# A change to a kernel

A Trainium2 kernel in raw Bass. Each change is traced through the code before it is run; then its result is given, and at the end why.

## The inputs

The reference program's inputs, by name, type and shape:

~~~text
x: float32 [16, 128, 128]
ctx_1024: float32 [16, 128, 128]
g_xattn: float32 [2]
g_ffn: float32 [2]
L0_xattn_w_q: float32 [128, 128]
L0_xattn_b_q: float32 [128]
L0_xattn_w_k: float32 [128, 128]
L0_xattn_b_k: float32 [128]
L0_xattn_w_v: float32 [128, 128]
L0_xattn_b_v: float32 [128]
L0_xattn_w_o: float32 [128, 128]
L0_xattn_b_o: float32 [128]
L0_ffn_gate_w: float32 [128, 64]
L0_ffn_shared_gate_w: float32 [128, 1]
L0_ffn_shared_gate_up_w: float32 [128, 512]
L0_ffn_shared_down_w: float32 [256, 128]
L0_ffn_expert_gate_up_w: float32 [64, 128, 128]
L0_ffn_expert_down_w: float32 [64, 64, 128]
L1_xattn_Wq: float32 [128, 128]
L1_xattn_bq: float32 [128]
L1_xattn_Wk: float32 [128, 128]
L1_xattn_bk: float32 [128]
L1_xattn_Wv: float32 [128, 128]
L1_xattn_bv: float32 [128]
L1_xattn_Wo: float32 [128, 128]
L1_xattn_bo: float32 [128]
L1_ffn_W: float32 [128, 128]
L1_ffn_b: float32 [128]
L1_ffn_V_r: float32 [128, 32]
L1_ffn_C: float32 [128, 32]
~~~

## The kernel

This version passes the check below. Parts that the changes do not touch are left out, as marked.

~~~python
from contextlib import ExitStack
import numpy as np
import concourse.bass as bass
from concourse import mybir
F32 = mybir.dt.float32
F16 = mybir.dt.float16
BF16 = mybir.dt.bfloat16
I32 = mybir.dt.int32
ALU = mybir.AluOpType
ACT = mybir.ActivationFunctionType
AXX = mybir.AxisListType.X
P = 128
NB = 16
D = 128
T = NB * P
HEADS, DH = 16, 8
G = 4
J = 4
SCALE = float(DH) ** -0.5
EXPERTS, TOPK, CAP = 64, 8, 64
# ... lines 21 to 23 left out
EG = 16
NG = EXPERTS // EG
DIG = 8
CH = NG * DIG
# ... lines 28 to 35 stand in the diff
    c[:, C_ID:C_ID + P] = np.eye(P)
# ... lines 37 to 50 stand in the diff
            return es.enter_context(nc.sbuf_tensor(name, shape, dt))
        def sem(name):
            return es.enter_context(nc.semaphore(name))
        bank = [es.enter_context(nc.psum_tensor(f"bank{i}", [P, 512], F32)) for i in range(8)]
        table = nc.dram_tensor("token_table", (T + 1, ROW), F32).ap()
# ... lines 56 to 75 stand in the diff
        negid_b = sb("negid_b", [P, P], BF16)
        tri_b = sb("tri_b", [P, P], BF16)
        ones_d = sb("ones_d", [P, G, 32])
        ident = CON[:, C_ID:C_ID + P]
# ... lines 80 to 87 stand in the diff
        KS = sb("KS", [P, 2, G, P], F16)
        VM = sb("VM", [P, 2, G, D])
        VM_p = VM[:, :, :, :].rearrange("p b g d -> p b (g d)")
        VM_blocks = [bass.AP(v.tensor, v.offset, [v.ap[0], [32, J], [D + DH, G], [1, DH]]) for v in (VM_p[:, 0, :], VM_p[:, 1, :])]
        NM = sb("NM", [P, G, J], BF16)
        E = STORE_B[:, :].rearrange("p (g n) -> p g n", g=G)
        RD = sb("RD", [P, D])
        CN = sb("CN", [P, 2, D])
        STATS = sb("STATS", [P, 2, 6])
        MV = sb("MV", [P, NB, 2])
        MV_now = sb("MV_now", [P, 2])
        RS3 = sb("RS3", [P, NB, 1])
        RS = RS3[:, :, 0]
        VE = sb("VE", [P, NB])
        NW = sb("NW", [P, 2, NB])
        TB = sb("TB", [P, NB, ROW])
        XNT = sb("XNT", [P, T])
        GW = sb("GW", [P, EXPERTS + 1])
        SGU = sb("SGU", [P, 2 * FS])
        SD = sb("SD", [P, 2, D])
        EGU = sb("EGU", [P, EXPERTS, 2 * FE])
        ED = sb("ED", [P, EXPERTS // 2, D])
        ROUTE = sb("ROUTE", [P, 4, NB, EXPERTS])
        LG = ROUTE[:, 0, :, :]
        LM = sb("LM", [P, NB, EXPERTS])
        MASK = sb("MASK", [P, NB, EXPERTS], BF16)
        POS = ROUTE[:, 1, :, :]
# ... lines 115 to 117 left out
        TOP = sb("TOP", [P, NB, 8])
        SUMS = sb("SUMS", [P, NB])
        SG = sb("SG", [P, NB])
        HOT = BIG[:, :].bitcast(F16).rearrange("p (w n e s) -> p w n e s", w=2, n=NB, s=DIG)
        GA = BIG[:, :].rearrange("p (c r) -> p c r", r=ROW)
# ... lines 123 to 135 left out
        HS = STORE_B[:, 1024:2048].rearrange("p (c n) -> p c n", c=2)
# ... lines 137 to 142 left out
        FVC = sb("FVC", [32, 2, D])
        zrow = sb("zrow", [1, ROW])
# ... lines 145 to 159 stand in the diff
        aggr_done, rs_step, rs_ready = sem("aggr_done"), sem("rs_step"), sem("rs_ready")
        zero_set, zero_st = sem("zero_set"), sem("zero_st")
        m_xn, m_tr, m_xt = sem("m_xn"), sem("m_tr"), sem("m_xt")
        m_lg, m_lgc, m_sub, m_exp, m_step, m_mask = (sem(n) for n in ("m_lg", "m_lgc", "m_sub", "m_exp", "m_step", "m_mask"))
        m_sg = sem("m_sg")
        m_pos, m_hot, m_ids, m_idx = sem("m_pos"), sem("m_hot"), sem("m_ids"), sem("m_idx")
        m_tab, m_tabw = sem("m_tab"), sem("m_tabw")
        g_in = [sem(f"g_in{g}") for g in range(NG)]
        g_tr, g_xt, g_up, g_tanh, g_h1, g_act, g_dn, g_yt, g_bk, g_ys, g_wd, g_own = (
            sem(n) for n in ("g_tr", "g_xt", "g_up", "g_tanh", "g_h1", "g_act", "g_dn", "g_yt", "g_bk", "g_ys", "g_wd", "g_own"))
        y_st = sem("y_st")
        h_mm, h_tanh, h_h1, h_act, h_dn, h_sh, h_x = (sem(n) for n in ("h_mm", "h_tanh", "h_h1", "h_act", "h_dn", "h_sh", "h_x"))
        p_in = [sem(f"p_in{i}") for i in range(4)]
        p_sum, p_x, p_st, p_mv = sem("p_sum"), sem("p_x"), sem("p_st"), sem("p_mv")
        f_w, f_wf, f_xn, f_tr, f_xt, f_mm, f_x = (sem(n) for n in ("f_w", "f_wf", "f_xn", "f_tr", "f_xt", "f_mm", "f_x"))
        f_st = [sem("f_st0"), sem("f_st1")]
        x_v = x.rearrange("(n p) d -> p n d", p=P)
        ctx_v = ctx.rearrange("(n p) d -> n p d", p=P)
# ... lines 178 to 180 left out
        def wait(eng, semaphore, value):
            if isinstance(value, int) and value <= 0:
                return
            eng.wait_ge(semaphore, value)
        def over_batches(eng, layer, step):
            def pair(i, last):
                for p in range(2):
                    step(i, p, NB * layer + 2 * i + p, last)
# ... lines 189 to 191 left out
            pair(NB // 2 - 1, True)
        block = es.enter_context(nc.Block())
# ... lines 194 to 200 stand in the diff
                b = i * 2 + p
                sp.dma_start(CXB[:, p, :], ctx_v[b, :, :]).then_inc(cx_in[p], 16)
            for p in range(2):
# ... lines 204 to 212 stand in the diff
            sp.dma_start(EGU[:, :, :], egu.rearrange("e h f -> h e f")).then_inc(ld_moe, 16)
            sp.dma_start(ED[:, :, :], edown.rearrange("(k u) i h -> (u i) k h", u=2)).then_inc(ld_moe, 16)
            sp.wait_ge(zero_set, 2)
            for n in range(4):
                sp.dma_start(parts_z[:, n * 4096:(n + 1) * 4096], ZERO).then_inc(zero_st, 16)
            sp.dma_start(table[0:1, :], zrow[:, :]).then_inc(zero_st, 16)
            with sp.Fori(1, NB // 2) as i:
                for p in range(2):
                    ctx_tile(i, p, i * 2 + p, False)
            sp.wait_ge(m_tab, 1)
            sp.dma_start(table[1:T + 1, :].rearrange("(n p) r -> p n r", p=P), TB[:, :, :]).then_inc(m_tabw, 16)
            for p in range(2):
                ctx_tile(0, p, NB + p, False)
            sp.wait_ge(y_st, 16 * CH)
            for n in range(NB):
                wait(sp, p_sum, n - 3)
                sp.dma_start(PART[:, n % 4, :], parts_v[n, :, :]).then_inc(p_in[n % 4], 16)
            with sp.Fori(1, NB // 2) as i:
                for p in range(2):
                    ctx_tile(i, p, i * 2 + (NB + p), False)
            for m in range(4):
                sp.wait_ge(f_x, m + 1)
                sp.dma_start(out_v[m], OT[:, m % 2, :, :]).then_inc(f_st[m % 2], 16)
            for s in f_st:
                sp.wait_ge(s, 32)
# ... lines 238 to 252 stand in the diff
            for g in range(NG):
                pool.wait_ge(m_idx, 1)
# ... lines 255 to 264 left out
                                            YS[:, c, :], None, bounds_check=T * TOPK - 1,
                                            oob_is_err=False).then_inc(y_st, 16)
# ... lines 267 to 308 stand in the diff
                                   start=True, stop=True)
                mm.then_inc(max_mm, 1)
            def scores(p, g, B):
                wait(pe, exp_done, B * 4 + (g - 1))
                t = bank[2 + g % 2]
                pe.matmul(t[:, :], KS[:, p, g, :], QM[:, p, g, :, :], start=True, stop=False)
                wait(pe, max_got, B * 4 + (g + 1))
                for j in range(J):
                    mm = pe.matmul(t[:, j * P:(j + 1) * P], NM[:, g, j:j + 1].to_broadcast([P, P]), negid_b[:, :],
                                   start=False, stop=(j == J - 1))
                mm.then_inc(score_mm, 1)
            def weighted(p, g, B):
                if g == 0:
                    wait(pe, ctx_done, B - 1)
                    wait(pe, v_done, B + 1)
                wait(pe, exp_done, B * 4 + (g + 1))
                acc = bank[5 + p]
                for j in range(J):
                    pe.matmul(acc[32 * j:32 * j + 32, 0:P], VM[:, p, g, 32 * j:32 * j + 32],
                              E[:, g, j * P:(j + 1) * P], start=(g == 0), stop=(g == G - 1), skip_group_check=True)
                for j in range(J):
                    mm = pe.matmul(acc[32 * j:32 * j + 32, P:2 * P], ones_d[:, g, :], E[:, g, j * P:(j + 1) * P],
                                   start=False, stop=(g == G - 1), skip_group_check=True)
                mm.then_inc(pv_mm, 1)
# ... lines 333 to 358 stand in the diff
                def step(i, p, B, last):
                    q = 1 - p
                    end = last and p == 1
                    first = isinstance(i, int) and i == 0 and p == 0
                    for g in range(G):
                        if g < 2:
                            max_pass(p, g + 2, B)
                        elif not end:
# ... lines 367 to 369 left out
                        elif not end:
                            scores(q, 0, B + 1)
                        if g > 0:
# ... lines 373 to 388 stand in the diff
                                o_project(layer, q, B - 1, x_done, B - 1)
                        if layer == 0 and first and g == 0:
                            pe.wait_ge(bias_set, 3)
                over_batches(pe, layer, step)
                weighted(1, G - 1, B0 + NB - 1)
                o_project(layer, 1, B0 + NB - 1, x_done, B0 + NB - 1)
            attention(0)
            for m in range(4):
                pe.wait_ge(m_xn, m + 1)
                pe.wait_ge(x_done, NB)
                for n in range(4):
                    mm = pe.transpose(bank[m][:, n * P:(n + 1) * P], TB[:, 4 * m + n, 0:D], ident)
                mm.then_inc(m_tr, 1)
            pe.wait_ge(ld_moe, 80)
            for m in range(4):
                pe.wait_ge(m_xt, m + 1)
                for n in range(4):
                    t = 4 * m + n
                    mm = pe.matmul(bank[4 + m][:, n * 65:(n + 1) * 65], XNT[:, t * P:(t + 1) * P], GW[:, :],
                                   start=True, stop=True)
                mm.then_inc(m_lg, 1)
# ... lines 410 to 418 left out
            def shared_down(m):
# ... lines 420 to 422 left out
                for n in range(4):
                    for c in range(2):
                        mm = pe.matmul(bank[4][:, n * P:(n + 1) * P], HS[:, c, n * P:(n + 1) * P], SD[:, c, :],
# ... lines 426 to 429 left out
            for h in range(2):
                pe.matmul(bank[6 + h][:, :], tri_b[:, :], MASK[:, 8 * h:8 * h + 8, :], start=True, stop=False)
                for t in range(8 * h + 7):
                    lo = max(8 * h, t + 1)
                    n = 8 * h + 8 - lo
                    mm = pe.matmul(bank[6 + h][:, (lo - 8 * h) * 64:512], ones_b[:, :],
# ... lines 436 to 438 left out
            for t in range(NB):
                pe.wait_ge(m_hot, t + 1)
                for g in range(NG):
                    mm = pe.matmul(bank[5][:, g * P:(g + 1) * P], HOT[:, 0, t, EG * g:EG * g + EG, :],
# ... lines 443 to 448 left out
            def expert_in(g):
                pe.wait_ge(g_in[g], 16 * DIG)
                for h in range(2):
# ... lines 452 to 455 left out
                    for s in range(4):
                        mm = pe.transpose(bank[h][:, s * P:(s + 1) * P], GA[:, g * DIG + 4 * h + s, 0:D], ident)
                    mm.then_inc(g_tr, 1)
            def expert_up(g):
# ... lines 460 to 462 left out
                for k in range(EG // 2):
                    for w in range(2):
                        for u in range(2):
                            e = 2 * k + u
                            mm = pe.matmul(bank[2 + w][64 * u:64 * u + 64, k * CAP:(k + 1) * CAP],
# ... lines 468 to 470 left out
            def expert_down(g):
# ... lines 472 to 477 left out
                for u in range(2):
                    o = bank[4 + u][:, :].rearrange("p (s k a) -> p s k a", s=DIG, k=EG // 2)
                    for k in range(EG // 2):
                        mm = pe.matmul(o[:, :, k, :], ED[64 * u:64 * u + 64, g * (EG // 2) + k, :],
# ... lines 482 to 484 left out
            def expert_back(g):
                pe.wait_ge(g_yt, g + 1)
                for h in range(2):
# ... lines 488 to 491 left out
                    for s in range(4):
                        mm = pe.transpose(bank[6 + h][:, s * P:(s + 1) * P],
                                          YT[:, 4 * h + s, :, :, :].rearrange("p k u a -> p (k u a)"), ident)
                    mm.then_inc(g_bk, 1)
# ... lines 496 to 503 left out
            for m in range(4):
# ... lines 505 to 507 left out
                pe.wait_ge(x_done, 2 * NB)
                for n in range(4):
                    mm = pe.transpose(bank[m % 2][:, n * P:(n + 1) * P], TB[:, 4 * m + n, 0:D], ident)
                mm.then_inc(f_tr, 1)
                pe.wait_ge(f_xt, m + 1)
                if m >= 2:
                    pe.wait_ge(f_x, m - 1)
                for n in range(4):
# ... lines 516 to 560 stand in the diff
                act.activation(E[:, g, :], bank[2 + g % 2][:, :], ACT.Exp, scale=SCALE).then_inc(exp_done, 1)
# ... lines 562 to 590 stand in the diff
                act.wait_ge(m_tr, m + 1)
                act.activation(XNT[:, m * 512:(m + 1) * 512], bank[m][:, :], ACT.Copy).then_inc(m_xt, 1)
            act.wait_ge(m_sub, 1)
            act.activation(LM[:, :, :], LM[:, :, :], ACT.Exp).then_inc(m_exp, 1)
            act.activation(SG[:, :], SG[:, :], ACT.Tanh, scale=0.5).then_inc(m_exp, 1)
            for m in range(4):
                for c in range(2):
# ... lines 598 to 600 left out
                    act.activation(TS_[:, c, :], bank[c][:, :], ACT.Tanh, scale=0.5).then_inc(h_tanh, 1)
            for g in range(NG):
                for h in range(2):
# ... lines 604 to 606 left out
                    act.activation(XG[:, g % 2, 4 * h:4 * h + 4, :], bank[h][:, :].rearrange("p (s n) -> p s n", s=4),
                                   ACT.Copy).then_inc(g_xt, 1)
# ... lines 609 to 611 left out
                act.activation(TG[:, :], bank[2][:, :], ACT.Tanh, scale=0.5).then_inc(g_tanh, 1)
# ... lines 613 to 615 left out
                for u in range(2):
                    act.activation(YT[:, :, :, u, :], bank[4 + u][:, :].rearrange("p (s k a) -> p s k a", s=DIG, a=DIG),
                                   ACT.Copy).then_inc(g_own, 1)
# ... lines 619 to 621 left out
            for m in range(4):
                act.wait_ge(f_tr, m + 1)
                act.activation(XNT[:, m * 512:(m + 1) * 512], bank[m % 2][:, :], ACT.Copy).then_inc(f_xt, 1)
        @block.vector
        def _(dve):
            steps_taken = [0]
            def rsqrt_of_variances(lo, hi):
                def link(ins):
                    steps_taken[0] += 1
                    ins.then_inc(rs_step, 1)
                    dve.wait_ge(rs_step, steps_taken[0])
                c = slice(lo, hi)
                link(dve.tensor_scalar(VE[:, c], MV[:, c, 1], EPS, None, ALU.add))
                link(dve.tensor_scalar(RS[:, c].bitcast(I32), VE[:, c].bitcast(I32), -0.5, RSQRT_SEED, ALU.mult, ALU.add))
                for n in range(3):
# ... lines 637 to 639 left out
                    ins = dve.scalar_tensor_tensor(out=RS[:, c], in0=NW[:, 1, c], scalar=1.5, in1=RS[:, c],
                                                   op0=ALU.add, op1=ALU.mult)
                    if n < 2:
                        link(ins)
                ins.then_inc(rs_ready, 1)
            def normalised(i, p, B):
                wait(dve, tr_mm, B - 1)
# ... lines 647 to 660 stand in the diff
                if n >= 2:
                    dve.wait_ge(mv_done, n - 1)
# ... lines 663 to 665 left out
                if n == 3:
# ... lines 667 to 669 left out
                    for p in range(2):
                        normalised(0, p, p)
# ... lines 672 to 677 stand in the diff
            def output_biases():
                dve.wait_ge(bias_mm, 1)
                dve.wait_ge(ld_b, 32)
                dve.tensor_tensor(WF[:, :], bank[6][:, 2 * D:3 * D], FWT[:, :], ALU.add).then_inc(bias_set, 1)
# ... lines 682 to 719 stand in the diff
                dve.reciprocal(RD[:, :], bank[5 + p][:, D:2 * D]).then_inc(recip_done, 1)
            def normalise_context(p, B):
                wait(dve, recip_done, B + 1)
                wait(dve, o_mm, B - 1)
                dve.tensor_tensor(CN[:, p, :], bank[5 + p][:, 0:D], RD[:, :], ALU.mult).then_inc(ctx_done, 1)
            def residual(layer, i, p, B):
                wait(dve, o_mm, B + 1)
                b = i * 2 + p
                dve.scalar_tensor_tensor(out=X[:, b, :], in0=bank[7][:, 0:D], scalar=TH[:, layer:layer + 1],
                                         in1=X[:, b, :], op0=ALU.mult, op1=ALU.add).then_inc(x_done, 1)
            def before_statistics(layer, B):
                wait(dve, x_done, B + 1)
                wait(dve, mv_done, B + (NB + NB * layer - 1))
            def before_mean_variance(layer, B):
                wait(dve, stat_done, B + (NB + NB * layer + 1))
                wait(dve, mv_done, B + (NB + NB * layer))
            def statistics(layer, i, p, B):
                dve.bn_stats(STATS[:, p, :], X[:, i * 2 + p, :]).then_inc(stat_done, 1)
            def mean_variance(layer, i, p, B):
                dve.bn_aggr(MV_now[:, :], STATS[:, p, :]).then_inc(aggr_done, 1)
            def keep_mean_variance(layer, i, p, B):
                wait(dve, aggr_done, B + 1)
                dve.tensor_copy(MV[:, i * 2 + p, :], MV_now[:, :]).then_inc(mv_done, 1)
            def attention(layer):
                B0 = NB * layer
# ... lines 745 to 801 stand in the diff
                dve.wait_ge(mv_done, NB * (2 * layer + 2))
            attention(0)
            rsqrt_of_variances(0, NB)
            dve.wait_ge(rs_ready, 3)
            for t in range(NB):
                ins = dve.tensor_scalar(TB[:, t, 0:D], X[:, t, :], MV[:, t, 0:1], RS[:, t:t + 1], ALU.subtract, ALU.mult)
                if t % 4 == 3:
                    ins.then_inc(m_xn, 1)
            step_n = [0]
            def link(ins):
                step_n[0] += 1
                ins.then_inc(m_step, 1)
# ... lines 814 to 820 left out
            for t in range(NB):
                ins = dve.max(TOP[:, t, :], LG[:, t, :])
            link(ins)
            for t in range(NB):
                ins = dve.match_replace(POS[:, t, :], TOP[:, t, :], LG[:, t, :], -3.0e38)
            dve.tensor_tensor(LM[:, :, :], LG[:, :, :], TOP[:, :, 0:1].to_broadcast([P, NB, EXPERTS]),
                              ALU.subtract).then_inc(m_sub, 1)
# ... lines 828 to 838 left out
            for h in range(2):
                ins = dve.tensor_copy(POS[:, 8 * h:8 * h + 8, :].rearrange("p n e -> p (n e)"), bank[6 + h][:, :])
# ... lines 841 to 918 left out
            for n in range(NB):
                dve.wait_ge(p_in[n % 4], 16 * (n // 4 + 1))
                dve.tensor_reduce(ysum[:, n % 2, :], PART[:, n % 4, :].rearrange("p (k d) -> p d k", k=TOPK), AXX,
                                  ALU.add).then_inc(p_sum, 1)
                dve.wait_ge(p_sum, n + 1)
                dve.scalar_tensor_tensor(out=X[:, n, :], in0=ysum[:, n % 2, :], scalar=TH[:, 2:3], in1=X[:, n, :],
                                         op0=ALU.mult, op1=ALU.add).then_inc(p_x, 1)
# ... lines 926 to 935 left out
            for t in range(NB):
                ins = dve.tensor_scalar(TB[:, t, 0:D], X[:, t, :], MV[:, t, 0:1], RS[:, t:t + 1], ALU.subtract, ALU.mult)
                if t % 4 == 3:
                    ins.then_inc(f_xn, 1)
            for m in range(4):
# ... lines 941 to 943 left out
                dve.scalar_tensor_tensor(out=OT[:, m % 2, :, :].rearrange("p n d -> p (n d)"), in0=bank[2 + m % 2][:, :],
                                         scalar=TH[:, 3:4], in1=X[:, 4 * m:4 * m + 4, :].rearrange("p n d -> p (n d)"),
                                         op0=ALU.mult, op1=ALU.add).then_inc(f_x, 1)
def kernel(x, ctx_1024, g_xattn, g_ffn, L0_xattn_w_q, L0_xattn_b_q, L0_xattn_w_k, L0_xattn_b_k, L0_xattn_w_v,
           L0_xattn_b_v, L0_xattn_w_o, L0_xattn_b_o, L0_ffn_gate_w, L0_ffn_shared_gate_w, L0_ffn_shared_gate_up_w,
           L0_ffn_shared_down_w, L0_ffn_expert_gate_up_w, L0_ffn_expert_down_w, L1_xattn_Wq, L1_xattn_bq,
           L1_xattn_Wk, L1_xattn_bk, L1_xattn_Wv, L1_xattn_bv, L1_xattn_Wo, L1_xattn_bo, L1_ffn_W, L1_ffn_b,
# ... lines 951 to 958 stand in the diff
              (a(L1_xattn_Wq).T, a(L1_xattn_Wk).T, a(L1_xattn_Wv).T, a(L1_xattn_Wo).T, a(L1_xattn_bq), a(L1_xattn_bk),
               a(L1_xattn_bv), a(L1_xattn_bo))]
    data = {
# ... lines 962 to 973 stand in the diff
        "sdown": a(L0_ffn_shared_down_w),
        "egu": a(L0_ffn_expert_gate_up_w),
        "edown": a(L0_ffn_expert_down_w),
# ... lines 977 to 982 left out
    for name, v in data.items():
        v = np.ascontiguousarray(v)
# ... lines 985 to 987 left out
    program(nc, out=out, **aps)
    r = run_bass_kernel_spmd(nc, [arrays], core_ids=[0])
    return r.results[0]["out_0"].reshape(NB, P, D)
~~~

## The check

Each version is built for the chip and then run in the instruction-level simulator with its race detector on. The run must end, and the outputs must be finite and agree with the reference within bounds. A version can fail by a data race, a semaphore race, a deadlock, NaN or inf, wrong values, a read of memory that it has not written, or a refusal by the build. The simulator fills memory that was never written with NaN and refuses most reads of bytes that still belong to an earlier tile.

## Change 1, to the kernel above

~~~diff
--- before.py
+++ after.py
@@ -28,8 +28,8 @@
 ROW = 256
 EPS = 1e-5
 RSQRT_SEED = float(0x5F3759DF)
-C_ID, C_TRI, C_QUAD, C_KLO, C_QLO, C_SPLIT, C_OWN, C_DIG, C_TOK, C_TOK8 = 0, 128, 256, 260, 261, 262, 265, 281, 289, 305
-NCONST = 321
+C_ID, C_TRI, C_QUAD, C_OWN, C_DIG, C_TOK, C_TOK8 = 0, 128, 256, 260, 276, 284, 300
+NCONST = 316
 def shape_constants():
     c = np.zeros((P, NCONST), np.float32)
     p = np.arange(P)
@@ -37,14 +37,12 @@
     c[:, C_TRI:C_TRI + P] = p[:, None] < p[None, :]
     for j in range(J):
         c[:, C_QUAD + j] = p // 32 == j
-    c[:, C_KLO] = (p % 32) // 8 >= 2
-    c[:, C_QLO] = (p // 8) % 2 == 1
     c[:, C_OWN:C_OWN + EG] = p[:, None] // DIG == np.arange(EG)[None, :]
     c[:, C_DIG:C_DIG + DIG] = np.arange(DIG)
     c[:, C_TOK:C_TOK + NB] = p[:, None] + P * np.arange(NB)[None, :] + 1
     c[:, C_TOK8:C_TOK8 + NB] = TOPK * (p[:, None] + P * np.arange(NB)[None, :])
     return c
-def program(nc, x, ctx, consts, wrep, wv, wo, brep, brow, bvcol, gates, gate_w, sgu, sdown, egu, edown,
+def program(nc, x, ctx, consts, wqkvo, bcol, brow, gates, gate_w, sgu, sdown, egu, edown,
             ffn_wt, ffn_vt, ffn_ct, out):
     with ExitStack() as es:
         def sb(name, shape, dt=F32):
@@ -56,20 +54,14 @@
         parts = nc.dram_tensor("expert_parts", (T * TOPK, D), F32).ap()
         X = sb("X", [P, NB, D])
         CON = sb("CON", [P, NCONST])
-        WREP = sb("WREP", [P, 2, 2, 512])
-        WV = sb("WV", [P, 2, D])
-        WO = sb("WO", [P, 2, D])
+        W = sb("W", [P, 2, 4, D])
+        BC = sb("BC", [P, 2, 3])
         NBO = 3 * D
-        NBR = 2 * 2 * 512 + NBO
         BIG = sb("BIG", [P, 8192])
         BR = BIG[:, 0:NBO]
         BR_rest = BIG[:, NBO:2 * NBO]
         BR_part = BIG[:, 2 * NBO:3 * NBO].bitcast(BF16).rearrange("p (k n) -> p k n", k=2)
-        BQK = sb("BQK", [P, 16])
-        BQ_rest = sb("BQ_rest", [P, 16])
-        BQ3 = sb("BQ3", [P, 3, 16], BF16)
-        B3 = sb("B3", [P, NBR], BF16)
-        BVC = sb("BVC", [P, 2])
+        B3 = sb("B3", [P, NBO], BF16)
         GT = sb("GT", [P, 4])
         TH = sb("TH", [P, 4])
         ones_b = sb("ones_b", [P, P], BF16)
@@ -80,8 +72,9 @@
         CXB = sb("CXB", [P, 2, D])
         XN = sb("XN", [P, 2, D])
         XC = sb("XC", [P, 2, 2 * D])
-        LO = sb("LO", [P, 2, 512], F16)
-        QS = sb("QS", [P, 1, 512], F16)
+        HL = sb("HL", [P, 2, 2, P], F16)
+        SEL = sb("SEL", [P, 2, 2, G, P], F16)
+        QS = sb("QS", [P, 512], F16)
         STORE_A = sb("STORE_A", [P, 2048])
         STORE_B = sb("STORE_B", [P, 2048])
         QM = STORE_A[:, :].bitcast(F16).rearrange("p (b g j q) -> p b g j q", b=2, g=G, j=J)
@@ -145,15 +138,15 @@
         OT = EGU[:, 0:8, :].rearrange("p (b n) d -> p b n d", b=2)
         ld_con, ld_w, ld_b, ld_moe, ld_ffn = (sem(n) for n in ("ld_con", "ld_w", "ld_b", "ld_moe", "ld_ffn"))
         ld_x = [sem(f"ld_x{m}") for m in range(4)]
-        ld_w0, ld_w1, ld_bqk, bqk_set, bqk_in = (sem(n) for n in ("ld_w0", "ld_w1", "ld_bqk", "bqk_set", "bqk_in"))
+        ld_w0, sel_zero, sel_set = sem("ld_w0"), sem("sel_zero"), sem("sel_set")
         cx_in = [sem("cx_in0"), sem("cx_in1")]
         const_set, dve_set, bias_mm, bias_set = sem("const_set"), sem("dve_set"), sem("bias_mm"), sem("bias_set")
         gates_done = sem("gates_done")
         max_mm, max_got, score_mm, exp_done, pv_mm = (sem(n) for n in ("max_mm", "max_got", "score_mm", "exp_done", "pv_mm"))
         xn_done, tr_mm, xc_done = sem("xn_done"), sem("tr_mm"), sem("xc_done")
-        q_mm, q_low, q_split = sem("q_mm"), sem("q_low"), sem("q_split")
-        q_masked, q_masked3 = sem("q_masked"), sem("q_masked3")
-        k_mm, k_low, k_split = sem("k_mm"), sem("k_low"), sem("k_split")
+        qk_mm, hi_done, split_done = sem("qk_mm"), sem("hi_done"), sem("split_done")
+        qs_mm, q_stacked, q_masked = sem("qs_mm"), sem("q_stacked"), sem("q_masked")
+        ks_mm, k_stacked = sem("ks_mm"), sem("k_stacked")
         v_mm, v_done = sem("v_mm"), sem("v_done")
         recip_done, ctx_done, o_mm, x_done, stat_done, mv_done = (
             sem(n) for n in ("recip_done", "ctx_done", "o_mm", "x_done", "stat_done", "mv_done"))
@@ -194,7 +187,6 @@
         @block.sync
         def _(sp):
             sp.dma_start(X[:, 0:4, :], x_v[:, 0:4, :]).then_inc(ld_x[0], 16)
-            sp.dma_start(BQK[:, :], brep.rearrange("(p c) -> p c", p=P)).then_inc(ld_bqk, 16)
             sp.dma_start(CON[:, :], consts).then_inc(ld_con, 16)
             def ctx_tile(i, p, B, last):
                 wait(sp, tr_mm, B - 1)
@@ -204,9 +196,9 @@
                 ctx_tile(0, p, p, False)
             for m in range(1, 4):
                 sp.dma_start(X[:, 4 * m:4 * m + 4, :], x_v[:, 4 * m:4 * m + 4, :]).then_inc(ld_x[m], 16)
-            sp.wait_ge(bqk_set, 2)
-            for k in range(3):
-                sp.dma_start(B3[32 * k:32 * k + 1, 0:2048], BQ3[:, k, :]).then_inc(bqk_in, 16)
+            sp.wait_ge(ld_w, 16)
+            sp.wait_ge(ld_ffn, 48)
+            sp.wait_ge(ld_b, 32)
             sp.dma_start(GW[:, :], gate_w).then_inc(ld_moe, 16)
             sp.dma_start(SGU[:, :], sgu).then_inc(ld_moe, 16)
             sp.dma_start(SD[:, :, :], sdown.rearrange("(c p) d -> p c d", p=P)).then_inc(ld_moe, 16)
@@ -238,15 +230,16 @@
         @block.gpsimd
         def _(pool):
             pool.memset(ones_b[:, :], 1.0).then_inc(const_set, 1)
-            pool.memset(B3[:, :], 0.0).then_inc(bqk_set, 1)
+            pool.memset(SEL[:, :, :, :, :], 0.0).then_inc(sel_zero, 1)
             pool.memset(ones_d[:, :, :], 0.0).then_inc(const_set, 1)
             pool.wait_ge(const_set, 2)
             for g in range(G):
                 pool.memset(ones_d[:, g, g * DH:(g + 1) * DH], 1.0).then_inc(const_set, 1)
             pool.memset(VM[:, :, :, :], 0.0).then_inc(const_set, 1)
+            pool.memset(B3[:, :], 0.0).then_inc(const_set, 1)
             pool.memset(zrow[:, :], float(T * TOPK)).then_inc(const_set, 1)
             pool.memset(ZERO, 0.0).then_inc(zero_set, 1)
-            pool.wait_ge(const_set, 8)
+            pool.wait_ge(const_set, 9)
             pool.memset(zrow[:, 0:D + EXPERTS], 0.0).then_inc(zero_set, 1)
             pool.wait_ge(zero_st, 80)
             pool.wait_ge(m_tabw, 16)
@@ -267,42 +260,44 @@
         @block.tensor
         def _(pe):
             def output_biases():
-                pe.wait_ge(ld_w, 48)
+                pe.wait_ge(ld_w, 16)
                 pe.wait_ge(ld_ffn, 48)
                 for layer in range(2):
-                    pe.matmul(bank[6][:, layer * D:(layer + 1) * D], BVC[:, layer:layer + 1].to_broadcast([P, P]),
-                              WO[:, layer, :], start=True, stop=True)
+                    pe.matmul(bank[6][:, layer * D:(layer + 1) * D], BC[:, layer, 2:3].to_broadcast([P, P]),
+                              W[:, layer, 3, :], start=True, stop=True)
                 pe.matmul(bank[6][:, 2 * D:3 * D], FVC[:, 0, :], FVC[:, 1, :], start=True, stop=True).then_inc(bias_mm, 1)
             def transposes(layer, i, p, B):
                 wait(pe, xn_done, B + 1)
                 pe.wait_ge(cx_in[p], i * 16 + (NB // 2 * layer + 1) * 16)
-                wait(pe, v_done, B)
+                wait(pe, split_done, B)
+                wait(pe, x_done, B - 3)
                 pe.transpose(bank[7][:, 0:D], XN[:, p, :], ident)
                 pe.transpose(bank[7][:, D:2 * D], CXB[:, p, :], ident).then_inc(tr_mm, 1)
-            def project(layer, which, moving, last_out):
+            def v_project(layer, p, B):
+                pe.matmul(bank[7][:, 0:D], XC[:, p, D:2 * D], W[:, layer, 2, :], start=True, stop=True).then_inc(v_mm, 1)
+            def qk_project(layer, p, B):
+                wait(pe, xc_done, B + 1)
+                for which in range(2):
+                    mm = pe.matmul(bank[7][:, (1 + which) * D:(2 + which) * D], W[:, layer, which, :],
+                                   XC[:, p, which * D:(which + 1) * D], start=True, stop=True)
+                mm.then_inc(qk_mm, 1)
+            def stack(which, done):
                 for g in range(G):
-                    pe.matmul(bank[4][:, g * P:(g + 1) * P], WREP[:, layer, which, g * P:(g + 1) * P], moving,
-                              start=True, stop=False)
-                    off = (layer * 2 + which) * 512 + g * P
-                    mm = pe.matmul(bank[4][:, g * P:(g + 1) * P], B3[:, off:off + P], ones_b[:, :],
-                                   start=False, stop=True)
-                mm.then_inc(last_out, 1)
-            def q_project(layer, p, B):
-                wait(pe, xc_done, B + 1)
-                wait(pe, k_split, B)
-                project(layer, 0, XC[:, p, 0:D], q_mm)
-            def k_project(layer, p, B):
-                wait(pe, q_split, B + 1)
-                project(layer, 1, XC[:, p, D:2 * D], k_mm)
-            def v_project(layer, p, B):
-                wait(pe, xc_done, B + 1)
-                wait(pe, x_done, B - 2)
-                pe.matmul(bank[7][:, 0:D], XC[:, p, D:2 * D], WV[:, layer, :], start=True, stop=True).then_inc(v_mm, 1)
+                    for part in range(2):
+                        mm = pe.matmul(bank[4][:, g * P:(g + 1) * P], SEL[:, which, part, g, :], HL[:, which, part, :],
+                                       start=(part == 0), stop=(part == 1))
+                mm.then_inc(done, 1)
+            def q_stack(B):
+                wait(pe, split_done, B + 1)
+                wait(pe, k_stacked, B)
+                stack(0, qs_mm)
+            def k_stack(B):
+                wait(pe, q_stacked, B + 1)
+                stack(1, ks_mm)
             def max_pass(p, g, B):
                 if g == 0:
                     wait(pe, q_masked, B + 1)
-                    wait(pe, q_masked3, B + 1)
-                    wait(pe, k_split, B + 1)
+                    wait(pe, k_stacked, B + 1)
                 wait(pe, max_got, B * 4 + (g - 1))
                 for j in range(J):
                     mm = pe.matmul(bank[g % 2][:, j * P:(j + 1) * P], QM[:, p, g, j, :], KS[:, p, g, :],
@@ -333,26 +328,29 @@
             def o_project(layer, p, B, read, value):
                 wait(pe, ctx_done, B + 1)
                 wait(pe, read, value)
-                off = 2048 + layer * D
-                pe.matmul(bank[7][:, 0:D], CN[:, p, :], WO[:, layer, :], start=True, stop=False)
+                off = layer * D
+                pe.matmul(bank[7][:, 0:D], CN[:, p, :], W[:, layer, 3, :], start=True, stop=False)
                 pe.matmul(bank[7][:, 0:D], ones_b[:, :], B3[:, off:off + D], start=False, stop=True).then_inc(o_mm, 1)
             def attention(layer):
                 B0 = NB * layer
                 pe.wait_ge(ld_con, 16)
                 transposes(layer, 0, 0, B0)
                 if layer == 0:
-                    pe.wait_ge(ld_w0, 16)
-                    pe.wait_ge(bqk_in, 48)
-                    pe.wait_ge(const_set, 8)
+                    pe.wait_ge(ld_w0, 32)
                 else:
-                    pe.wait_ge(ld_w1, 16)
-                q_project(layer, 0, B0)
-                k_project(layer, 0, B0)
-                if layer == 0:
-                    output_biases()
+                    pe.wait_ge(ld_w, 16)
+                qk_project(layer, 0, B0)
                 v_project(layer, 0, B0)
                 transposes(layer, 0, 1, B0 + 1)
-                q_project(layer, 1, B0 + 1)
+                if layer == 0:
+                    pe.wait_ge(sel_set, 1)
+                q_stack(B0)
+                k_stack(B0)
+                qk_project(layer, 1, B0 + 1)
+                if layer == 0:
+                    pe.wait_ge(const_set, 9)
+                    output_biases()
+                q_stack(B0 + 1)
                 max_pass(0, 0, B0)
                 max_pass(0, 1, B0)
                 scores(0, 0, B0)
@@ -373,16 +371,21 @@
                             weighted(p, g - 1, B)
                         elif not first:
                             weighted(q, G - 1, B - 1)
+                        if g == 0 and not last:
+                            transposes(layer, i + 1, p, B + 2)
                         if g == 0 and not end:
-                            k_project(layer, q, B + 1)
+                            k_stack(B + 1)
+                        if g == 1 and not last:
+                            qk_project(layer, p, B + 2)
+                        if g == 1 and not end:
+                            if last:
+                                wait(pe, x_done, B - 1)
                             v_project(layer, q, B + 1)
-                        if g == 1 and not last:
-                            transposes(layer, i + 1, p, B + 2)
-                        if g == 2 and not last:
-                            q_project(layer, p, B + 2)
+                        if g == 3 and not last:
+                            q_stack(B + 2)
                         if g == 3 and not first:
                             if not last:
-                                o_project(layer, q, B - 1, xc_done, B + 3)
+                                o_project(layer, q, B - 1, split_done, B + 3)
                             elif p == 0:
                                 o_project(layer, q, B - 1, v_done, B + 2)
                             else:
@@ -516,45 +519,45 @@
                     t = 4 * m + n
                     pe.matmul(bank[2 + m % 2][:, n * P:(n + 1) * P], XNT[:, t * P:(t + 1) * P], WF[:, :],
                               start=True, stop=False)
-                    mm = pe.matmul(bank[2 + m % 2][:, n * P:(n + 1) * P], ones_b[:, :], B3[:, 2048 + 2 * D:NBR],
+                    mm = pe.matmul(bank[2 + m % 2][:, n * P:(n + 1) * P], ones_b[:, :], B3[:, 2 * D:NBO],
                                    start=False, stop=True)
                 mm.then_inc(f_mm, 1)
         @block.scalar
         def _(act):
-            act.dma_start(WREP[:, 0, :, :], wrep[:, 0, :, :]).then_inc(ld_w0, 16)
-            act.dma_start(WV[:, :, :], wv).then_inc(ld_w, 16)
-            act.dma_start(WO[:, :, :], wo).then_inc(ld_w, 16)
-            act.dma_start(BVC[:, :], bvcol).then_inc(ld_w, 16)
+            act.dma_start(W[:, 0, :, :], wqkvo[:, 0, :, :]).then_inc(ld_w0, 16)
+            act.dma_start(BC[:, :, :], bcol).then_inc(ld_w0, 16)
+            act.dma_start(W[:, 1, :, :], wqkvo[:, 1, :, :]).then_inc(ld_w, 16)
             act.dma_start(GT[:, :], gates.rearrange("(a n) -> a n", a=1).to_broadcast([P, 4])).then_inc(ld_b, 16)
             act.dma_start(BR[:, :], brow.rearrange("(a n) -> a n", a=1).to_broadcast([P, NBO])).then_inc(ld_b, 16)
             act.dma_start(FWT[:, :], ffn_wt).then_inc(ld_ffn, 16)
             act.dma_start(FVC[:, 0, :], ffn_vt).then_inc(ld_ffn, 16)
             act.dma_start(FVC[:, 1, :], ffn_ct).then_inc(ld_ffn, 16)
-            act.dma_start(WREP[:, 1, :, :], wrep[:, 1, :, :]).then_inc(ld_w1, 16)
             act.wait_ge(ld_b, 32)
             act.activation(TH[:, :], GT[:, :], ACT.Tanh).then_inc(gates_done, 1)
             def transposed(p, B):
                 wait(act, tr_mm, B + 1)
                 wait(act, v_mm, B - 1)
                 act.activation(XC[:, p, :], bank[7][:, 0:2 * D], ACT.Copy).then_inc(xc_done, 1)
-            def q_low_part(B):
-                wait(act, q_mm, B + 1)
-                wait(act, q_split, B)
-                act.activation(LO[:, 0, :], bank[4][:, :], ACT.Copy, scale=CON[:, C_QLO:C_QLO + 1]).then_inc(q_low, 1)
-            def k_low_part(B):
-                wait(act, k_mm, B + 1)
-                wait(act, k_split, B)
-                act.activation(LO[:, 1, :], bank[4][:, :], ACT.Copy, scale=CON[:, C_KLO:C_KLO + 1]).then_inc(k_low, 1)
-            def q_mask3(p, B):
-                wait(act, q_split, B + 1)
-                wait(act, score_mm, B * 4 - 4)
-                act.activation(QM[:, p, :, J - 1, :], QS[:, 0, :].rearrange("p (g q) -> p g q", g=G), ACT.Copy,
-                               scale=CON[:, C_QUAD + J - 1:C_QUAD + J]).then_inc(q_masked3, 1)
             def values(p, B):
                 wait(act, v_mm, B + 1)
                 wait(act, pv_mm, B * 4 - 4)
                 act.activation(VM_blocks[p], bank[7][:, 0:D].rearrange("p (j g d) -> p j g d", j=J, g=G),
                                ACT.Copy).then_inc(v_done, 1)
+            def high_parts(layer, B):
+                wait(act, qk_mm, B + 1)
+                wait(act, ks_mm, B)
+                act.activation(HL[:, 0, 0, :], bank[7][:, D:2 * D], ACT.Identity, bias=BC[:, layer, 0:1])
+                act.activation(HL[:, 1, 0, :], bank[7][:, 2 * D:3 * D], ACT.Identity,
+                               bias=BC[:, layer, 1:2]).then_inc(hi_done, 1)
+            def q_stack_out(B):
+                wait(act, qs_mm, B + 1)
+                wait(act, q_masked, B)
+                act.activation(QS[:, :], bank[4][:, :], ACT.Copy).then_inc(q_stacked, 1)
+            def k_stack_out(p, B):
+                wait(act, ks_mm, B + 1)
+                wait(act, score_mm, B * 4 - 4)
+                act.activation(KS[:, p, :, :].rearrange("p g k -> p (g k)"), bank[4][:, :],
+                               ACT.Copy).then_inc(k_stacked, 1)
             def exponentials(g, B):
                 wait(act, score_mm, B * 4 + (g + 1))
                 wait(act, pv_mm, B * 4 + (g - 3))
@@ -562,29 +565,31 @@
             def attention(layer):
                 B0 = NB * layer
                 transposed(0, B0)
-                q_low_part(B0)
-                k_low_part(B0)
-                q_mask3(0, B0)
                 values(0, B0)
+                high_parts(layer, B0)
                 transposed(1, B0 + 1)
-                q_low_part(B0 + 1)
+                q_stack_out(B0)
+                k_stack_out(0, B0)
+                high_parts(layer, B0 + 1)
                 exponentials(0, B0)
                 def step(i, p, B, last):
                     end = last and p == 1
                     q = 1 - p
                     for g in range(G):
+                        if g == 0 and not end:
+                            q_stack_out(B + 1)
                         if g < 3:
                             exponentials(g + 1, B)
                         elif not end:
                             exponentials(0, B + 1)
+                        if g == 0 and not last:
+                            transposed(p, B + 2)
                         if g == 0 and not end:
-                            q_mask3(q, B + 1)
-                            k_low_part(B + 1)
+                            k_stack_out(q, B + 1)
+                        if g == 1 and not end:
                             values(q, B + 1)
                         if g == 1 and not last:
-                            transposed(p, B + 2)
-                        if g == 2 and not last:
-                            q_low_part(B + 2)
+                            high_parts(layer, B + 2)
                 over_batches(act, layer, step)
             attention(0)
             for m in range(4):
@@ -647,14 +652,6 @@
                 b = i * 2 + p
                 dve.tensor_scalar(XN[:, p, :], X[:, b, :], MV[:, b, 0:1], RS3[:, b, :],
                                   ALU.subtract, ALU.mult).then_inc(xn_done, 1)
-            dve.wait_ge(ld_bqk, 16)
-            dve.tensor_copy(BQ3[:, 0, :], BQK[:, :]).then_inc(dve_set, 1)
-            dve.wait_ge(dve_set, 1)
-            dve.tensor_tensor(BQ_rest[:, :], BQK[:, :], BQ3[:, 0, :], ALU.subtract).then_inc(dve_set, 1)
-            dve.wait_ge(dve_set, 2)
-            dve.tensor_copy(BQ3[:, 1, :], BQ_rest[:, :]).then_inc(dve_set, 1)
-            dve.wait_ge(dve_set, 3)
-            dve.tensor_tensor(BQ3[:, 2, :], BQ_rest[:, :], BQ3[:, 1, :], ALU.subtract).then_inc(bqk_set, 1)
             for n in range(NB):
                 if n % 4 == 0:
                     dve.wait_ge(ld_x[n // 4], 16)
@@ -672,6 +669,15 @@
                     dve.wait_ge(ld_con, 16)
                     dve.tensor_scalar(negid_b[:, :], ident, -1.0, None, ALU.mult).then_inc(dve_set, 1)
                     dve.tensor_copy(tri_b[:, :], CON[:, C_TRI:C_TRI + P]).then_inc(dve_set, 1)
+                    dve.wait_ge(sel_zero, 1)
+                    rows = ident.rearrange("p (j g d) -> p j g d", j=J, g=G)
+                    for g in range(G):
+                        for part in range(2):
+                            for t in range(2):
+                                for which, term in ((0, 2 * t + part), (1, 2 * part + t)):
+                                    out_rows = SEL[:, which, part, g, :].rearrange("p (j t d) -> p j t d", j=J, t=4)
+                                    ins = dve.tensor_copy(out_rows[:, :, term, :], rows[:, :, g, :])
+                    ins.then_inc(sel_set, 1)
             dve.wait_ge(mv_done, NB)
             rsqrt_of_variances(4, NB)
             dve.wait_ge(rs_ready, 2)
@@ -682,38 +688,36 @@
                 dve.tensor_tensor(BR[:, 0:2 * D], bank[6][:, 0:2 * D], BR[:, 0:2 * D], ALU.add).then_inc(bias_set, 1)
                 dve.wait_ge(bias_set, 2)
                 dve.tensor_copy(BR_part[:, 0, :], BR[:, :]).then_inc(dve_set, 1)
+                dve.wait_ge(dve_set, 3)
+                dve.tensor_tensor(BR_rest[:, :], BR[:, :], BR_part[:, 0, :], ALU.subtract).then_inc(dve_set, 1)
+                dve.wait_ge(dve_set, 4)
+                dve.tensor_copy(BR_part[:, 1, :], BR_rest[:, :]).then_inc(dve_set, 1)
+                dve.wait_ge(dve_set, 5)
+                dve.tensor_tensor(BR[:, :], BR_rest[:, :], BR_part[:, 1, :], ALU.subtract).then_inc(dve_set, 1)
                 dve.wait_ge(dve_set, 6)
-                dve.tensor_tensor(BR_rest[:, :], BR[:, :], BR_part[:, 0, :], ALU.subtract).then_inc(dve_set, 1)
-                dve.wait_ge(dve_set, 7)
-                dve.tensor_copy(BR_part[:, 1, :], BR_rest[:, :]).then_inc(dve_set, 1)
-                dve.wait_ge(dve_set, 8)
-                dve.tensor_tensor(BR[:, :], BR_rest[:, :], BR_part[:, 1, :], ALU.subtract).then_inc(dve_set, 1)
-                dve.wait_ge(dve_set, 9)
-                dve.tensor_copy(B3[0:1, 2048:NBR], BR_part[0:1, 0, :])
-                dve.tensor_copy(B3[32:33, 2048:NBR], BR_part[32:33, 1, :])
-                dve.tensor_copy(B3[64:65, 2048:NBR], BR[64:65, :]).then_inc(bias_set, 1)
+                dve.wait_ge(const_set, 9)
+                dve.tensor_copy(B3[0:1, 0:NBO], BR_part[0:1, 0, :])
+                dve.tensor_copy(B3[32:33, 0:NBO], BR_part[32:33, 1, :])
+                dve.tensor_copy(B3[64:65, 0:NBO], BR[64:65, :]).then_inc(bias_set, 1)
             def maxima(g, B):
                 wait(dve, max_mm, B * 4 + (g + 1))
                 wait(dve, score_mm, B * 4 + (g - 3))
                 dve.tensor_reduce(NM[:, g, :], bank[g % 2][:, :].rearrange("p (j k) -> p j k", j=J), AXX,
                                   ALU.max).then_inc(max_got, 1)
-            def q_parts(B):
-                wait(dve, q_low, B + 1)
-                wait(dve, q_masked, B)
-                wait(dve, q_masked3, B)
-                dve.tensor_tensor(QS[:, 0, :], bank[4][:, :], LO[:, 0, :], ALU.subtract).then_inc(q_split, 1)
+            def low_parts(layer, B):
+                wait(dve, hi_done, B + 1)
+                for which in range(2):
+                    ins = dve.scalar_tensor_tensor(out=HL[:, which, 1, :], in0=bank[7][:, (1 + which) * D:(2 + which) * D],
+                                                   scalar=BC[:, layer, which:which + 1], in1=HL[:, which, 0, :],
+                                                   op0=ALU.add, op1=ALU.subtract)
+                ins.then_inc(split_done, 1)
             def q_mask(p, B):
-                wait(dve, q_split, B + 1)
+                wait(dve, q_stacked, B + 1)
                 wait(dve, score_mm, B * 4 - 4)
-                for j in range(J - 1):
-                    ins = dve.tensor_scalar(QM[:, p, :, j, :], QS[:, 0, :].rearrange("p (g q) -> p g q", g=G),
+                for j in range(J):
+                    ins = dve.tensor_scalar(QM[:, p, :, j, :], QS[:, :].rearrange("p (g q) -> p g q", g=G),
                                             CON[:, C_QUAD + j:C_QUAD + j + 1], None, ALU.mult)
                 ins.then_inc(q_masked, 1)
-            def k_parts(p, B):
-                wait(dve, k_low, B + 1)
-                wait(dve, score_mm, B * 4 - 4)
-                dve.tensor_tensor(KS[:, p, :, :].rearrange("p g k -> p (g k)"), bank[4][:, :], LO[:, 1, :],
-                                  ALU.subtract).then_inc(k_split, 1)
             def reciprocals(p, B):
                 wait(dve, pv_mm, B * 4 + 4)
                 wait(dve, ctx_done, B)
@@ -745,57 +749,55 @@
                 if layer > 0:
                     for p in range(2):
                         normalised(0, p, B0 + p)
-                q_parts(B0)
+                low_parts(layer, B0)
                 q_mask(0, B0)
-                k_parts(0, B0)
+                low_parts(layer, B0 + 1)
                 if layer == 0:
                     output_biases()
                 maxima(0, B0)
                 maxima(1, B0)
-                q_parts(B0 + 1)
                 def step(i, p, B, last):
                     q = 1 - p
                     end = last and p == 1
                     first = isinstance(i, int) and i == 0
                     one_back = i - 1 if p == 0 else i
+                    alone = first and p == 0
                     for g in range(G):
-                        if g == 0 and not first:
-                            residual(layer, i - 1, p, B - 2)
+                        if g == 0 and not last:
+                            normalised(i + 1, p, B + 2)
+                        if g == 3 and not alone:
+                            residual(layer, one_back, q, B - 1)
+                            before_statistics(layer, B - 1)
                         if g == 1 and not first:
-                            before_statistics(layer, B - 2)
+                            before_mean_variance(layer, B - 2)
                         if g < 2:
                             maxima(g + 2, B)
                         elif not end:
                             maxima(g - 2, B + 1)
                         if g == 0 and not end:
                             q_mask(q, B + 1)
-                        if g == 1:
-                            if not first:
-                                statistics(layer, i - 1, p, B - 2)
-                            if not end:
-                                k_parts(q, B + 1)
-                        if g == 2 and not (first and p == 0):
-                            if not first:
-                                before_mean_variance(layer, B - 2)
+                        if g == 1 and not first:
+                            mean_variance(layer, i - 1, p, B - 2)
+                        if g == 1 and not alone:
                             reciprocals(q, B - 1)
-                            if not first:
-                                mean_variance(layer, i - 1, p, B - 2)
+                        if g == 1 and not first:
+                            keep_mean_variance(layer, i - 1, p, B - 2)
+                        if g == 1 and not alone:
                             normalise_context(q, B - 1)
-                            if not first:
-                                keep_mean_variance(layer, i - 1, p, B - 2)
-                        if g == 0 and not last:
-                            normalised(i + 1, p, B + 2)
-                        if g == 3 and not last:
-                            q_parts(B + 2)
+                        if g == 2 and not last:
+                            low_parts(layer, B + 2)
+                        if g == 3 and not alone:
+                            statistics(layer, one_back, q, B - 1)
                 over_batches(dve, layer, step)
                 n = NB // 2 - 1
                 B1 = B0 + NB - 1
                 reciprocals(1, B1)
                 normalise_context(1, B1)
                 for p in range(2):
-                    residual(layer, n, p, B1 - 1 + p)
-                    before_statistics(layer, B1 - 1 + p)
-                    statistics(layer, n, p, B1 - 1 + p)
+                    if p == 1:
+                        residual(layer, n, p, B1 - 1 + p)
+                        before_statistics(layer, B1 - 1 + p)
+                        statistics(layer, n, p, B1 - 1 + p)
                     before_mean_variance(layer, B1 - 1 + p)
                     mean_variance(layer, n, p, B1 - 1 + p)
                     keep_mean_variance(layer, n, p, B1 - 1 + p)
@@ -951,8 +953,6 @@
            L1_ffn_V_r, L1_ffn_C):
     import concourse.bacc as bacc
     from concourse.bass_utils import run_bass_kernel_spmd
-    g, j, t, d = np.meshgrid(np.arange(G), np.arange(J), np.arange(4), np.arange(DH), indexing="ij")
-    cols = ((J * j + g) * DH + d + 0 * t).reshape(-1)
     a = np.asarray
     layers = [(a(L0_xattn_w_q), a(L0_xattn_w_k), a(L0_xattn_w_v), a(L0_xattn_w_o), a(L0_xattn_b_q), a(L0_xattn_b_k),
                a(L0_xattn_b_v), a(L0_xattn_b_o)),
@@ -962,12 +962,9 @@
         "x": a(x).reshape(T, D),
         "ctx": a(ctx_1024).reshape(T, D),
         "consts": shape_constants(),
-        "wrep": np.stack([np.stack([w[0][:, cols], w[1][:, cols]], 1) for w in layers], 1),
-        "wv": np.stack([w[2] for w in layers], 1),
-        "wo": np.stack([w[3] for w in layers], 1),
-        "brep": np.concatenate([w[k][cols] for w in layers for k in (4, 5)]),
+        "wqkvo": np.stack([np.stack(w[0:4], 1) for w in layers], 1),
+        "bcol": np.stack([np.stack(w[4:7], 1) for w in layers], 1),
         "brow": np.concatenate([layers[0][7], layers[1][7], a(L1_ffn_b)]),
-        "bvcol": np.stack([w[6] for w in layers], 1),
         "gates": np.concatenate([a(g_xattn), a(g_ffn)]),
         "gate_w": np.concatenate([a(L0_ffn_gate_w), a(L0_ffn_shared_gate_w)], 1),
         "sgu": a(L0_ffn_shared_gate_up_w),
~~~

### Trace

1. The diff, in order.
- Constants: C_KLO, C_QLO and C_SPLIT go; NCONST is 316.
- Buffers: WREP/WV/WO become `W [P,2,4,D]`, bias columns become `BC [P,2,3]`, B3 shrinks to NBO, BQK/BQ_rest/BQ3 go, and HL and SEL replace LO.
- Semaphores: the q_/k_ chains are replaced by qk_mm, hi_done, split_done, qs_mm, q_stacked, q_masked, ks_mm, k_stacked, sel_zero and sel_set; ld_w1 and bqk_* go.
- SP: the bias DMAs go and three load waits come in.
- Pool: a SEL memset comes second, the B3 memset moves after VM, and const_set now ends at 9.
- PE: Q and K are projected into bank 7 columns D:3D, and selection matmuls go to bank 4; step order and waits change.
- ACT: high_parts, q_stack_out and k_stack_out.
- DVE: SEL built at n == 3, low_parts, four masks, residual and statistics moved.
- Host: wqkvo and bcol.

2. Host shapes. `np.stack(w[0:4], 1)` gives [D,4,D], and stacking layers on axis 1 gives [D,2,4,D], which matches W. `w[4:7]` is bq, bk, bv, so `BC[:, layer, 2:3]` is bv. Both agree.

3. SEL arithmetic. Rows of `ident` split as (j g d), head 4j+g, which is what the old `cols` used. For Q, term 2t+part puts the high part on terms 0 and 2 and the low part on 1 and 3; for K, 2·part+t puts high on 0, 1 and low on 2, 3. The old C_QLO (`(p//8)%2==1`) and C_KLO (`>=2`) gave the same pattern. One-hot fp16 selections accumulate in fp32 and return the fp16 values, so the numbers hold.

4. dve_set counts. negid is 1, tri is 2; output_biases then raises 3, 4, 5, 6 with waits on 3, 4, 5, 6. B3 copies follow `dve.wait_ge(const_set, 9)`. Pool counts: ones_b 1, ones_d 2, four slices 6, VM 7, B3 8, zrow 9. Consistent.

5. Bank 7, columns 0:D, middle step B. Is values(B) finished before transposes(B+2) overwrites it, now that the v_done wait is gone? That transpose waits split_done B+2; low_parts(B+1) waits hi_done B+2; ACT issues values(B) before high_parts(B+1) in step B-1 at g == 1. The Trainium skill's PSUM page calls ScalarE's queue strict FIFO, so this chain covers values(B). Its other wait, x_done B-1, covers residual(B-2), which DVE runs in step B-1 at g == 3.

6. Could high_parts(B+2) read bank 7 while v_project(B+1) writes it? ACT runs `values(q, B + 1)` first, which waits v_mm B+2, so that matmul has ended. o_project(B-1) waits split_done B+3, after both readers. In the final pair, `wait(pe, x_done, B - 1)` and the v_done and x_done arguments stand in. The bank is serialised there.

7. HL and bank 4. high_parts(B) waits ks_mm B, so both stacks of B-1 have read HL. q_stack waits k_stacked B and k_stack waits q_stacked B+1, so bank 4 alternates. QS is overwritten only after q_masked B. These links hold for B = 0, 1 and in the loop.

8. Deadlock, first trip. PE: transposes 0, qk 0, v 0, transposes 1 (split_done 1), q_stack 0, k_stack 0, qk 1, biases, q_stack 1. ACT: transposed 0, values 0, high 0, transposed 1, q_stack_out 0, k_stack_out 0, high 1. DVE: low 0, q_mask 0, low 1, biases. Each wait meets a producer placed earlier. In the loop, residual(B-1) at g == 3 waits o_mm B, and that matmul needs ctx_done B (DVE g == 1) and split_done B+3 (DVE g == 2), both before it. No cycle.

9. Statistics counts. Step B g == 1 waits stat_done B+15 in layer 0: 16 initial plus batches through B-2, the last at step B-1 g == 3. The tail skips residual for p == 0 because step B1 already ran it. Counts agree.

10. Removed waits. The old prologue of PE had, before the first q_project:
`pe.wait_ge(bqk_in, 48)` and `pe.wait_ge(const_set, 8)`.
Now `pe.wait_ge(const_set, 9)` stands only after qk_project(layer, 1, B0+1). What did the early wait protect? ones_b and B3 have no PE reader until output_biases or later, and ones_d is first read by weighted, after the new wait. One further protected buffer is VM: Pool's `pool.memset(VM[:, :, :, :], 0.0).then_inc(const_set, 1)` and ACT's `values`, which writes `VM_blocks[p]`, slices of the same VM.

11. Is Pool's VM memset still ordered before values(0, 0)? That activation waits `v_mm` 1 and `pv_mm` -4, which is skipped. v_project(0) follows qk_project(0), whose waits are xc_done 1 and ld_w0 32; xc_done follows tr_mm 1, which follows xn_done 1, cx_in and ld_con. ACT's own earlier waits are ld_b, tr_mm and v_mm. None carries a Pool increment.

12. Could DVE carry it through xn_done? `normalised(0, p, p)` is issued before `dve.wait_ge(sel_zero, 1)`, and sel_zero belongs to a memset that Pool issues before VM's, so it would not order VM even later. PE waits sel_set only after v_project(0). Three omitted lines precede normalised in the n == 3 branch; the parallel code just below (wait mv_done, rsqrt, wait rs_ready) suggests their content, but they are not shown. On the printed lines nothing links const_set 7 to v_mm 1.

13. Consequence. Pool zeroes all of VM while ACT may write its diagonal blocks for batch 0: two engines write the same SBUF bytes without a semaphore. The old chain const_set 8 → PE → v_mm → values closed this. PE's later wait on 9 precedes weighted, so reads see a finished memset, but that does not order the two writers. Even if Pool ordinarily finishes first, no semaphore says so. values(1) at step 0 g == 1 does lie behind PE's wait, because v_project(1) follows it.

14. Weighing. Bank 7, the stacking chain, the counts and the arithmetic close. The open place is the pair of writes to VM at batch 0, unordered on every schedule. The race detector should report it before any value is compared; a late memset would erase V blocks of batch 0, but that is only possible. The forecast is a data race, with the unshown lines as the remaining doubt.

Verdict before the run: it fails with a data race (chance of passing: 10 in 100).

### Result

The version failed with a data race.

~~~text
RaceCondition: Single-core race (core 0)
WRITE(VM) without proper synchronization with prior op WRITE(VM) which is Pool instruction #12, but this WRITE is only synchronized with Pool instructions through #4.
Prior Instruction I-180 :  PL Memset out=[dt.float32@VM_set:[[1024, 128], [1, 1024]]] mode=Const constant=0  update:S[const_set]++1
Current Instruction I-2588 : ACT Activation wait:S[v_mm]>=1 out=[dt.float32@VM_set:[[1024, 128], [32, 4], [136, 4], [1, 8]]] in=[dt.float32@bank7_set:[[512, 128], [1, 128]], 0, 1, 0] func=ActivationFunctionType.Copy  update:S[v_done]++1
~~~

## Trying a fix

Steps 10 to 13 found it: Pool #12 is the VM memset, raising `const_set` to 7, and the ACT write waiting `v_mm` 1 is `values(0, B0)`, covered only through Pool #4. That writer needs the memset's completion; a wait on ACT supplies it directly.

~~~diff
--- before.py
+++ after.py
@@ -566,4 +566,6 @@
                 B0 = NB * layer
                 transposed(0, B0)
+                if layer == 0:
+                    act.wait_ge(const_set, 9)
                 values(0, B0)
                 high_parts(layer, B0)
~~~

Count 9 includes the VM memset and is the last increment of `const_set`, so no later one can race the wait. ACT now writes VM only after Pool has zeroed it, and `values` for later batches follow on the same queue. Pool reaches 9 waiting only on its own count 2, so no cycle arises. The remaining risk is a second race in bank 7 or the moved residuals, hidden by this early stop. Chance of passing: 85 in 100.

The patched version passed the check.

The run confirms that with the ACT wait the version ends with no race and accepted values; the patched version was not run on a chip. The patch cures the fault. Count 9 also covers the B3 and `zrow` memsets, which `values(0, B0)` does not need, so that copy's overlap with them is given up. Moving PE's `pe.wait_ge(const_set, 9)` ahead of `v_project(layer, 0, B0)` looks sufficient too, but was not run.

## Why change 1 failed

The rule comes from the code and the message: two engines writing the same SBUF bytes need a semaphore chain between them. In the passing kernel `pe.wait_ge(const_set, 8)` stood before the first projection, so the later V projection's increment carried the finished memset to ACT.

A chip is exposed too: the Trainium skill's architecture page calls unsynced access to the same memory a real hazard. A late memset would erase batch 0's V blocks (not run).

The trace in hindsight. Steps 10 to 13 decided it and hold.

Step 12 left three unshown lines open as possible links; the message settles that they give none for this pair. Steps 5 to 9 closed the bank 7, bank 4, deadlock and statistics questions; the patched version leaves those lines as they were and passes the check, so the check found no second fault behind the first there.

To carry over. When a change moves a start-up wait later in one engine's stream, list every buffer whose initialising write it covered, including those written by another engine that inherited the order through a later semaphore, and check each first access again.
